# A change to a kernel

A Trainium2 kernel in raw Bass. Each change is traced through the code before it is run; then its result is given, and at the end why.

## The inputs

From the reference program:

~~~python
kernel_name = 'mk_adaln_attn_ffn_d1_seqx_r4_608ff7'
~~~

The reference program's inputs, by name, type and shape:

~~~text
x: float32 [64, 64, 512]
itok_B_0_7: int32 [64]
itok_B_0_6: int32 [64]
L0_cond_weights: float32 [8, 64, 64]
L0_attn_Wq: float32 [512, 2048]
L0_attn_Wk: float32 [512, 2048]
L0_attn_Wv: float32 [512, 2048]
L0_attn_Wb: float32 [512, 16]
L0_attn_bb: float32 [16]
L0_attn_Wg: float32 [512, 2048]
L0_attn_Wo: float32 [2048, 512]
L0_attn_qconv_w: float32 [2048, 4]
L0_attn_qconv_b: float32 [2048]
L0_attn_kconv_w: float32 [2048, 4]
L0_attn_kconv_b: float32 [2048]
L0_attn_qn_w: float32 [128]
L0_attn_qn_b: float32 [128]
L0_attn_kn_w: float32 [128]
L0_attn_kn_b: float32 [128]
L0_cond2_W: float32 [512, 512]
L0_cond2_A: float32 [8, 16, 512]
L0_cond2_Bm: float32 [8, 512, 16]
L0_cond2_scalings: float32 [8]
L0_ffn_weight: float32 [512, 512]
L0_ffn_bias: float32 [512]
~~~

## The kernel

This version passes the check below. Parts that the changes do not touch are left out, as marked.

~~~python
from contextlib import ExitStack
import concourse.bass as bass
from concourse import mybir
F32 = mybir.dt.float32
F32R = mybir.dt.float32r
BF16 = mybir.dt.bfloat16
I32 = mybir.dt.int32
ALU = mybir.AluOpType
ACT = mybir.ActivationFunctionType
AX = mybir.AxisListType
P = 128
LN_EPS = 1e-5
FFN_EPS = 1e-8
QB = 127.0
ROUND = 1.5 * 2.0**23
SPLIT_ORDER = [("o", 0), ("o", 1), ("o", 2), ("o", 3), ("q", 1), ("k", 1), ("g", 1), ("v", 0), ("v", 1),
# ... lines 17 to 23 stand in the diff
    H = Wb.shape[1]
    DK = Wq.shape[1] // H
    KC = D // P
    TOK = B * L
    GROUP = 1024
    HALF = 512
    GROUPS = TOK // GROUP
    TILES = GROUP // P
    HT = HALF // P
    ROWS = GROUP // L
    HROWS = HALF // L
    SET = 4
    SETS = H // SET
    UNITS = SET * 2
# ... lines 38 to 45 left out
               for n, w in (("q", Wq), ("k", Wk), ("g", Wg))}
    wv_parts = Wv.rearrange("(k p) (s c) -> s k p c", p=P, s=SETS)
# ... lines 48 to 53 stand in the diff
            return ctx.enter_context(nc.sbuf_tensor(name, shape, dt))
        def bank(name):
# ... lines 56 to 60 left out
        og_hi, og_lo = sb("og_hi", [P, SET, GROUP], F32R), sb("og_lo", [P, SET, GROUP], F32R)
        acc = sb("acc", [P, TILES, D])
        w_hi = {n: sb(f"w{n}_hi", [P, KC, P], F32R) for n in "qkg"}
        w_lo = {n: sb(f"w{n}_lo", [P, KC, P], F32R) for n in "qkg"}
# ... lines 65 to 72 stand in the diff
        ident_bf = sb("ident_bf", [P, P], BF16)
# ... lines 74 to 80 stand in the diff
        bb_col = sb("bb_col", [H, 1])
        ad_scale = sb("ad_scale", [P, B])
        subj_row = sb("subj_row", [1, B], I32)
        cond_pair = sb("cond_pair", [P, TILES, P])
        beta_tok = sb("beta_tok", [P, TILES, H])
# ... lines 86 to 127 stand in the diff
            return (g * SETS + s) * n + (k + begins_at.get(name, 0))
        def of_group(name, g, n, k):
            return g * n + (k + begins_at.get(name, 0))
# ... lines 131 to 150 left out
            eng.sem_inc(S["passed"], 1)
# ... lines 152 to 156 left out
        def _(sp):
# ... lines 158 to 167 left out
            for i, (cw, cb) in enumerate(((qconv_w, qconv_b), (kconv_w, kconv_b))):
                for s in range(SETS):
                    sp.dma_start(conv_tab[:, s, i, :, 0:4], cw.rearrange("(s j p) t -> s p j t", s=SETS, p=P)[s]
                                 ).then_inc(S["setup_in"], 16)
                    sp.dma_start(conv_tab[:, s, i, :, 4:5], cb.rearrange("(s j p o) -> s p j o", s=SETS, p=P, o=1)[s]
                                 ).then_inc(S["setup_in"], 16)
            for n, w, b in (("q", qn_w, qn_b), ("k", kn_w, kn_b)):
# ... lines 175 to 181 stand in the diff
            sp.dma_start(v[:, 3, 64:65], scalings.rearrange("(n o u) -> n o u", o=1, u=1).broadcast_to([NAD, RANK, 1])
                         ).then_inc(S["setup_in"], 16)
            sp.wait_ge(S["setup_ev"], 4)
            for t in range(KC):
                sp.dma_start(w2t_rows[t * P:(t + 1) * P, :], og_src[:, t, :]).then_inc(S["w2t_out"], 16)
            sp.wait_ge(S["setup_act"], 4)
# ... lines 188 to 198 stand in the diff
                sp.dma_start(raw_slot(name, c), set_src(name, j, 0)).then_inc(S[f"raw_in{c % RAW_SLOTS}"], 16)
            with sp.Fori(0, GROUPS) as g:
                sp.wait_ge(S["pv"], of_set("pv", g, 0, UNITS, 0))
# ... lines 202 to 211 left out
                for u in range(2):
                    sp.wait_ge(S["keep_done"], of_group("keep_done", g, 4, 2 * u + 2))
                    sp.dma_start(keep_rows[:, bass.ds(g * GROUP + u * HALF, HALF)], r["qk"[u]][0:H, :]
                                 ).then_inc(S["keep_out"], 16)
                with sp.Fori(0, SETS) as s:
                    nxt = (s + 1) % SETS
# ... lines 218 to 231 stand in the diff
                                     ).then_inc(S[f"raw_in{(NFIRST + c) % RAW_SLOTS}"], 16)
                for c in range(KC):
# ... lines 234 to 239 stand in the diff
            for i in range(2):
                sp.wait_ge(S[f"out_done{i}"], 16 * GROUPS * TILES // 2)
        @block.gpsimd
        def _(pool):
# ... lines 244 to 270 left out
            with pool.Fori(0, GROUPS) as g:
                with pool.Fori(0, SETS) as s:
# ... lines 273 to 278 left out
                    def split_next(first, last):
                        for c in range(first, last):
# ... lines 281 to 286 left out
                            else:
                                used = 2 * j if j else UNITS
# ... lines 289 to 294 stand in the diff
                            nc.gpsimd.tensor_scalar(r[x_][:], r[x_][:], ln[x_][:, 2:3], ln[x_][:, 1:2],
                                                    ALU.mult, ALU.add).then_inc(S[f"aff_{x_}"], 1)
# ... lines 297 to 315 stand in the diff
                    split("o", c, block_no(g, SETS, c + 1), NFIRST + c, slot_loads(g, SETS, c))
                for i in range(TILES):
                    pool.wait_ge(S["scaled"], of_group("scaled", g, TILES, i + 1))
                    t = gt[i % 2]
                    nc.gpsimd.tensor_tensor(t[:], t[:], bias_b[:], ALU.add).then_inc(S["out_ready"], 1)
                    pool.wait_ge(S["out_ready"], of_group("out_ready", g, TILES, i + 1))
                    nc.gpsimd.tensor_tensor(t[:], t[:], acc[:, i, :], ALU.add).then_inc(S["bias_added"], 1)
        @block.vector
        def _(dve):
            raise_own(dve, "dve")
            count = [0]
            def step(ins):
                count[0] += 1
                ins.then_inc(S["setup_dve"], 1)
                dve.wait_ge(S["setup_dve"], count[0])
# ... lines 331 to 352 left out
            for t in range(KC):
                f = acc[:, KC + t, :]
                step(V.tensor_scalar(f, f, st[:, 6, t:t + 1], ROUND, ALU.mult, ALU.add))
            for t in range(KC):
# ... lines 357 to 371 stand in the diff
            dve.wait_ge(S["setup_pe"], 10)
            for t in range(KC):
                V.tensor_copy(tern[:, :, t * P:(t + 1) * P],
                              h_banks[t][:].bitcast(BF16)[:, 0:D].rearrange("p (k c) -> p k c", k=KC)
# ... lines 376 to 378 left out
            with dve.Fori(0, GROUPS) as g:
# ... lines 380 to 383 left out
                for u in range(2):
                    dve.wait_ge(S["beta_done"], of_group("beta_done", g, 2, u + 1))
                    row = r["qk"[u]][0:H, :]
                    V.tensor_scalar(row, y["qk"[u]][0:H, :], -1.0, 1.0, ALU.mult, ALU.add).then_inc(S["keep_done"], 1)
                    dve.wait_ge(S["keep_done"], of_group("keep_done", g, 4, 2 * u + 1))
                    V.memset(rows8(row)[:, :, 0:1], 0.0).then_inc(S["keep_done"], 1)
                dve.wait_ge(S["beta_t"], of_group("beta_t", g, 1, 1))
                V.tensor_copy(beta_tok[:].rearrange("p i h -> p (i h)"), m0[:, 0:TILES * H]).then_inc(S["beta_tok_done"], 1)
                with dve.Fori(0, SETS) as s:
# ... lines 393 to 407 stand in the diff
                        yy, pp = rows8(y[x_][:]), rows8(pj[x_][:])
                        for k in range(1, 4):
# ... lines 410 to 418 left out
                    def evacuate_v(i):
                        dve.wait_ge(S["v_mm"], of_set("v_mm", g, s, TILES, i + 1))
                        if i == 0:
                            dve.wait_ge(S["pv"], of_set("pv", g, s, UNITS, 0))
                            dve.wait_ge(S["beta_tok_done"], of_group("beta_tok_done", g, 1, 1))
                        bt = beta_tok[:, i, bass.ds(s * SET, SET)].rearrange("p (h o) -> p h o", o=1).broadcast_to([P, SET, P])
                        V.tensor_tensor(v[:, i, :].rearrange("p (h c) -> p h c", h=SET),
                                        gen[i % 2][:].rearrange("p (h c) -> p h c", h=SET), bt, ALU.mult
                                        ).then_inc(S["v_ev"], 1)
                    def weigh(n):
                        dve.wait_ge(S["scores"], of_set("scores", g, s, UNITS, n + 1))
# ... lines 430 to 436 stand in the diff
                        dve.wait_ge(S["gated"], of_set("gated", g, s, UNITS, n + 1))
                        V.tensor_tensor(t[:], m1[:], t[:], ALU.mult).then_inc(S["og_done"], 1)
                        dve.wait_ge(S["og_done"], of_set("og_done", g, s, UNITS, n + 1))
                        V.tensor_copy(hi, t[:]).then_inc(S["oghi_done"], 1)
                        dve.wait_ge(S["oghi_done"], of_set("oghi_done", g, s, UNITS, n + 1))
                        V.tensor_tensor(lo, t[:], hi.bitcast(F32), ALU.subtract).then_inc(S["oglo_done"], 1)
                    def scan(n):
                        dve.wait_ge(S[f"keep_in{n % 2}"], of_set(f"keep_in{n % 2}", g, s, UNITS // 2 * 16, 16 * (n // 2 + 1)))
                        dve.wait_ge(S["pv"], of_set("pv", g, s, UNITS, n))
                        V.tensor_tensor_scan(decay[:], keep[:, n % 2, :], ident4[:].rearrange("p a b -> p (a b)"),
                                             0.0, ALU.mult, ALU.add).then_inc(S["scanned"], 1)
                    def accumulate(i):
# ... lines 449 to 473 stand in the diff
                    for i in range(HT, TILES):
                        accumulate(i)
# ... lines 476 to 491 left out
                def quantize(u):
# ... lines 493 to 515 left out
                    for i in range(HT):
                        no = HT * u + i
                        a = r["q"] if i % 2 else r["k"]
                        V.tensor_scalar(a[:], h_banks[i][:], st[:, 7, i:i + 1], QB, ALU.mult, ALU.min).then_inc(S["qa"], 1)
                        dve.wait_ge(S["qa"], of_group("qa", g, TILES, no + 1))
                        V.tensor_scalar(a[:], a[:], -QB, ROUND, ALU.max, ALU.add).then_inc(S["qb"], 1)
# ... lines 522 to 537 stand in the diff
                quantize(0)
                scale_out(0)
# ... lines 540 to 543 left out
        def _(act):
            raise_own(act, "act")
            A = nc.scalar
# ... lines 547 to 550 left out
            with act.Fori(0, GROUPS) as g:
# ... lines 552 to 555 left out
                for u in range(2):
                    act.wait_ge(S["z_mm"], of_group("z_mm", g, 2, u + 1))
                    A.activation(y["qk"[u]][0:H, :], h_banks[2 + u][0:H, :], ACT.Sigmoid, bias=bb_col[:]
                                 ).then_inc(S["beta_done"], 1)
                with act.Fori(0, SETS) as s:
# ... lines 561 to 577 stand in the diff
                                     bias=conv[:, i, j, 4:5]).then_inc(S[f"tap0_{x_}"], 1)
                    def silus(x_, n):
                        act.wait_ge(S[f"tap_{x_}"], of_set(f"tap_{x_}", g, s, UNITS * 3, 3 * n + 3))
                        A.activation(s_hi[x_][:], y[x_][:], ACT.Silu).then_inc(S[f"shi_{x_}"], 1)
                        act.wait_ge(S[f"shi_{x_}"], of_set(f"shi_{x_}", g, s, UNITS, n + 1))
# ... lines 583 to 604 stand in the diff
                    for i in range(HT * u, HT * u + HT):
                        act.wait_ge(S["x2_t"], of_group("x2_t", g, TILES, i + 1))
                        A.activation(og_hi[:, :, i * P:(i + 1) * P], gen[i % 2][:].rearrange("p (k c) -> p k c", k=KC),
# ... lines 608 to 619 left out
                def turned(u):
                    for i in range(HT):
                        no = HT * u + i
# ... lines 623 to 630 stand in the diff
                turned(0)
                row_stats(1)
                turned(1)
        @block.tensor
        def _(pe):
            raise_own(pe, "pe")
            T = nc.tensor
            def three(psum, pairs, start=True, stop=True):
                last = None
                for n, (lh, ll, rh, rl) in enumerate(pairs):
                    for m, (a, b) in enumerate(((lh, rh), (lh, rl), (ll, rh))):
                        last = T.matmul(psum, a, b, start=start and n == 0 and m == 0,
                                        stop=stop and n == len(pairs) - 1 and m == 2)
                return last
            pe.wait_ge(S["setup_in"], 16 * SETUP_LOADS)
            pe.wait_ge(S["setup_dve"], 7)
            for k in range(KC):
# ... lines 648 to 651 left out
                for t in range(KC):
                    mm = T.transpose(gen[k % 2][:, t * P:(t + 1) * P], acc[:, t, k * P:(k + 1) * P], ident[:])
                mm.then_inc(S["setup_pe"], 1)
            for k in range(KC):
                mm = T.transpose(m0[:, k * P:(k + 1) * P], v[:, 0, k * P:(k + 1) * P], ident[:])
            mm.then_inc(S["setup_pe"], 1)
            for k in range(KC):
                mm = T.transpose(m1[:, k * P:(k + 1) * P], v[:, 1, k * P:(k + 1) * P], ident[:])
# ... lines 660 to 666 stand in the diff
                mm.then_inc(S["setup_pe"], 1)
            pe.wait_ge(S["setup_ev"], 8)
            pe.wait_ge(S["setup_dve"], SETUP_DVE)
            with pe.Fori(0, GROUPS) as g:
                pe.wait_ge(S["cond_in"], of_group("cond_in", g, 16 * ROWS, 16 * ROWS))
                pe.wait_ge(S["xqt_ev"], of_group("xqt_ev", g, TILES, 0))
                for i in range(TILES):
# ... lines 674 to 676 left out
                    for k in range(KC):
                        mm = T.matmul(gen[i % 2][:, k * P:(k + 1) * P], v[:, i, k * P:(k + 1) * P],
# ... lines 679 to 686 left out
                for u in range(2):
# ... lines 688 to 691 left out
                    for i in range(HT):
                        no = HT * u + i
                        mm = T.transpose(m0[:, no * H:(no + 1) * H], y["qk"[u]][0:H, i * P:(i + 1) * P],
                                         ident[0:H, 0:H])
                mm.then_inc(S["beta_t"], 1)
                with pe.Fori(0, SETS) as s:
                    def variance(n):
# ... lines 699 to 709 stand in the diff
                            c = SPLIT_ORDER.index((x_, j)) + 1 if j else {"q": -2, "k": -1, "g": 0}[x_]
                            pe.wait_ge(S["w_split"], block_no(g, s, c))
                        if x_ == "q":
                            pe.wait_ge(S["gated"], of_set("gated", g, s, UNITS, n))
                        elif x_ == "k":
                            pe.wait_ge(S["tap_k"], of_set("tap_k", g, s, UNITS * 3, 3 * n))
                        else:
                            pe.wait_ge(S["tap_q"], of_set("tap_q", g, s, UNITS * 3, 3 * n + 3))
                        three(pj[x_][:], [(w_hi[x_][:, k, :], w_lo[x_][:, k, :], ht_hi[:, k, cols], ht_lo[:, k, cols])
                                          for k in range(KC)]).then_inc(S[f"proj_{x_}"], 1)
                    def values(i):
# ... lines 721 to 727 stand in the diff
                        three(gen[i % 2][:], [(ht_hi[:, k, cols], ht_lo[:, k, cols], w_hi["v"][:, k, :], w_lo["v"][:, k, :])
# ... lines 729 to 748 stand in the diff
                            mm = T.matmul(m1[:, cols], v[:, HT * (n % 2) + i, (n // 2) * P:(n // 2 + 1) * P],
                                          decay[:, cols], start=True, stop=True)
                        mm.then_inc(S["pv"], 1)
                    def project_out(i):
                        if i == 0:
                            pe.wait_ge(S["w_split"], block_no(g, s, 4))
# ... lines 755 to 784 stand in the diff
                    for i in range(HT, TILES):
                        project_out(i)
                def turn_x2(u):
                    for i in range(HT * u, HT * u + HT):
# ... lines 789 to 792 left out
                        for k in range(KC):
                            mm = T.transpose(gen[i % 2][:, k * P:(k + 1) * P], acc[:, i, k * P:(k + 1) * P], ident[:])
                        mm.then_inc(S["x2_t"], 1)
# ... lines 796 to 802 stand in the diff
                def dense(u):
                    if u == 0:
                        pe.wait_ge(S["w_split"], block_no(g, SETS, KC))
                        pe.wait_ge(S["gated"], of_set("gated", g, SETS, UNITS, 0))
                    for i in range(HT):
# ... lines 808 to 810 left out
                        cols = slice(u * HALF + i * P, u * HALF + (i + 1) * P)
# ... lines 812 to 814 left out
                    for i in range(HT):
                        cols = slice(i * P, (i + 1) * P)
                        three(h_banks[i][:], [(s_hi["q"][:, cols], s_lo["q"][:, cols], b_hi[:], b_lo[:])],
                              start=False).then_inc(S["h_mm"], 1)
                def ffn(u):
                    def turn(i):
                        no = HT * u + i
                        pe.wait_ge(S["quant"], of_group("quant", g, TILES, no + 1))
                        pe.wait_ge(S["x2_lo"], of_group("x2_lo", g, TILES, TILES))
                        if no >= 2:
# ... lines 825 to 831 stand in the diff
                        pe.wait_ge(S["xqt_ev"], of_group("xqt_ev", g, TILES, no + 1))
# ... lines 833 to 839 stand in the diff
                    for i in range(HT):
# ... lines 841 to 873 left out
~~~

## The check

Each version is built for the chip and then run in the instruction-level simulator with its race detector on. The run must end, and the outputs must be finite and agree with the reference within bounds. A version can fail by a data race, a semaphore race, a deadlock, NaN or inf, wrong values, a read of memory that it has not written, or a refusal by the build. The simulator fills memory that was never written with NaN and refuses most reads of bytes that still belong to an earlier tile. The race detector takes semaphore waits and drains, with what follows from them, as order. Queue order serves between TensorE's matmuls and transposes, except in the row-tile case below; on another engine it does not order a compute instruction's write after an earlier compute instruction's read, whatever the distance. It also counts as data races, when nothing orders them, two engines on one PSUM bank and 32-partition quadrant, reads included; two matmuls from different row tiles of one tiling mode into one bank and quadrant; and two Pool instructions in which different Q7 cores both read or both write the same 16 partitions, the cores being counted from each operand's start partition. A wait on an engine's compute instruction covers its earlier compute instructions. Most reads of SBUF or PSUM bytes last written under another tensor's name are refused, padding included.

## Change 1, to the kernel above

~~~diff
--- before.py
+++ after.py
@@ -17,7 +17,7 @@
                ("q", 2), ("k", 2), ("g", 2), ("v", 2), ("v", 3), ("q", 3), ("k", 3), ("g", 3),
                ("q", 0), ("k", 0), ("g", 0)]
 FIRST_BLOCKS = [("v", 0), ("v", 1), ("v", 2), ("v", 3), ("q", 0), ("k", 0), ("g", 0)]
-RAW_SLOTS = 4
+RAW_SLOTS = 2
 def adaln_attn_ffn(nc, x, subjects, adapters, cond_w, Wq, Wk, Wv, Wb, bb, Wg, Wo, qconv_w, qconv_b,
                    kconv_w, kconv_b, qn_w, qn_b, kn_w, kn_b, W2, A2, B2, scalings, ffn_w, ffn_b, out):
     B, L, D = x.shape
@@ -48,6 +48,7 @@
     wo_rows = Wo.rearrange("(s j p) d -> s j p d", s=SETS, j=SET)
     keep_rows = nc.dram_tensor("keep_rows", [H, TOK], F32).ap()
     w2t_rows = nc.dram_tensor("w2t_rows", [D, D], F32).ap()
+    lora_parts = nc.dram_tensor("lora_parts", [4, P, D], F32).ap()
     gamma_row = nc.dram_tensor("gamma_row", [D], F32).ap()
     with ExitStack() as ctx:
         def sb(name, shape, dt=F32):
@@ -65,8 +66,6 @@
         w_hi["v"], w_lo["v"] = sb("wv_hi", [P, KC, D], F32R), sb("wv_lo", [P, KC, D], F32R)
         w_hi["o"], w_lo["o"] = sb("wo_hi", [P, SET, D], F32R), sb("wo_lo", [P, SET, D], F32R)
         raw = sb("raw", [P, RAW_SLOTS, D])
-        a_hi, a_lo = sb("a_hi", [P, KC, P], F32R), sb("a_lo", [P, KC, P], F32R)
-        b_hi, b_lo = sb("b_hi", [P, D], F32R), sb("b_lo", [P, D], F32R)
         wb_hi, wb_lo = sb("wb_hi", [P, KC, P], F32R), sb("wb_lo", [P, KC, P], F32R)
         tern = sb("tern", [P, KC, D], BF16)
         ident = sb("ident", [P, P])
@@ -74,7 +73,6 @@
         ident4 = sb("ident4", [P, HT, P])
         center = sb("center", [P, P], F32R)
         mean = sb("mean", [P, P], F32R)
-        gamma_b, bias_b = sb("gamma_b", [P, D]), sb("bias_b", [P, D])
         conv_tab = sb("conv_tab", [P, SETS, 2, SET, 5])
         conv = sb("conv", [P, 2, SET, 5])
         ln = {"q": sb("ln_q", [P, 3]), "k": sb("ln_k", [P, 3])}
@@ -86,42 +84,50 @@
         y = {n: sb(f"y_{n}", [P, HALF]) for n in "qk"}
         s_hi = {n: sb(f"s_hi_{n}", [P, HALF], F32R) for n in "qk"}
         s_lo = {n: sb(f"s_lo_{n}", [P, HALF], F32R) for n in "qk"}
+        c_ = {n: sb(f"c_{n}", [P, HALF]) for n in "qk"}
+        sq_hi = {n: sb(f"sq_hi_{n}", [P, HALF], F32R) for n in "qk"}
+        sq_lo = {n: sb(f"sq_lo_{n}", [P, HALF], F32R) for n in "qk"}
         r = {n: sb(f"r_{n}", [P, HALF]) for n in "qk"}
+        t_ = {n: sb(f"t_{n}", [P, HALF]) for n in "qk"}
         keep = sb("keep", [P, 2, HALF])
         decay = sb("decay", [P, HALF])
-        gt = [sb("gt0", [P, HALF]), sb("gt1", [P, HALF])]
-        xq = sb("xq", [P, 2, D], BF16)
-        xqt = sb("xqt", [P, 2, KC, P], BF16)
+        gt = [sb(f"gt{i}", [P, HALF]) for i in range(3)]
+        gamma_b, bias_b = c_["q"], c_["k"]
+        a_hi, a_lo = (t[:].rearrange("p (k c) -> p k c", k=KC) for t in (sq_hi["q"], sq_lo["q"]))
+        b_hi, b_lo = sq_hi["k"], sq_lo["k"]
+        xq = [decay[:, :].bitcast(BF16)[:, i * D:(i + 1) * D] for i in range(2)]
+        xqt = [keep[:, i, :].bitcast(BF16)[:, 0:D] for i in range(2)]
         st = sb("st", [P, 12, HT])
         og_src = v[:, 4:8, :]
         eps_ln = sb("eps_ln", [P, 1])
-        SETUP_LOADS = 2 * KC + 1 + KC + 4 * SETS + 4 + 1 + 1 + 1 + 2
+        SETUP_LOADS = 2 * KC + 1 + KC + 4 * SETS + 4 + 1 + 1 + 2
         SETUP_DVE = 33
         pj = {"q": bank("pj_q"), "k": bank("pj_k")}
         pj["g"] = pj["q"]
         cen = {"q": bank("cen_q"), "k": bank("cen_k")}
         m0, m1 = bank("m0"), bank("m1")
-        var = {"q": m0, "k": m1}
         gen = [bank("gen0"), bank("gen1")]
+        var = {"q": gen[0], "k": gen[1]}
+        wo_banks = [cen["q"], cen["k"]]
         h_banks = [pj["q"], pj["k"], cen["q"], cen["k"]]
-        names = """passed setup_in wb_in gamma_out gamma_in w2t_out setup_pool setup_dve setup_act setup_pe setup_ev
-            x_in cond_in acc_in keep_out raw_in0 raw_in1 raw_in2 raw_in3
+        names = """passed setup_in wb_in gamma_out lora_out lora_in rows_in w2t_out setup_pool setup_dve setup_act setup_pe setup_ev
+            x_in cond_in acc_in keep_out raw_in0 raw_in1
             keep_in0 keep_in1 out_done0 out_done1
             conv_ready w_hi_done w_split aff_q aff_k sqlo_q sqlo_k bias_added out_ready
             ht_mm ht_hi_done ht_lo_done z_mm beta_done keep_done beta_t beta_tok_done
             proj_q proj_k proj_g cen_q cen_k var_q var_k scores pv v_mm o_mm
-            tap0_q tap0_k shi_q shi_k silu_q silu_k sqhi_q sqhi_k sq_q sq_k rs_q rs_k r2_q r2_k gated
+            tap0_q tap0_k shi_q shi_k silu_q silu_k sqhi_q sqhi_k sq_q sq_k cc_q cc_k rs_q rs_k r2_q r2_k gated
             tap_q tap_k slo_q slo_k t2_q t2_k u_q u_k n_q n_k v_ev scanned weighed og_done oghi_done
             oglo_done acc_done
             x2_t x2_hi x2_lo xa_mm xam xam_hi xam_lo w2_mm h_mm ssq absmax small seed quant qa qb xq_t xqt_ev
             ffn_mm scaled""".split()
         S = {n: sem(n) for n in names}
         RAISED = {
-            "pe": ["ht_mm", "pv", "h_mm", "o_mm"],
+            "pe": ["ht_mm", "pv", "h_mm", "o_mm", "ffn_mm"],
             "dve": ["quant", "scaled", "tap_q", "tap_k", "acc_done", "scanned", "oglo_done", "weighed", "og_done",
-                    "u_q", "u_k", "n_q", "n_k"],
-            "act": ["xqt_ev", "gated"],
-            "pool": ["bias_added"],
+                    "t2_q", "t2_k", "slo_q", "slo_k", "n_q"],
+            "act": ["xqt_ev", "gated", "cc_q", "cc_k"],
+            "pool": ["bias_added", "n_k", "sqlo_q", "sqlo_k"],
         }
         begins_at = {name: 1 for group in RAISED.values() for name in group}
         def of_set(name, g, s, n, k):
@@ -175,7 +181,6 @@
                 sp.dma_start(ln[n][:, 0:1], w.rearrange("(p o) -> p o", o=1)).then_inc(S["setup_in"], 16)
                 sp.dma_start(ln[n][:, 1:2], b.rearrange("(p o) -> p o", o=1)).then_inc(S["setup_in"], 16)
             sp.dma_start(bb_col[:], bb.rearrange("(p o) -> p o", o=1)).then_inc(S["setup_in"], 16)
-            sp.dma_start(bias_b[:], ffn_b.rearrange("(o d) -> o d", o=1).broadcast_to([P, D])).then_inc(S["setup_in"], 16)
             sp.dma_start(subj_row[:], subjects.rearrange("(o b) -> o b", o=1)).then_inc(S["setup_in"], 16)
             sp.dma_start(v[:, 3, 0:B].bitcast(I32), adapters.rearrange("(o b) -> o b", o=1).broadcast_to([P, B])
                          ).then_inc(S["setup_in"], 16)
@@ -188,11 +193,13 @@
             sp.wait_ge(S["setup_dve"], 15)
             sp.dma_start(gamma_row.rearrange("(t p) -> p t", p=P), st[:, 1, :]).then_inc(S["gamma_out"], 16)
             sp.wait_ge(S["gamma_out"], 16)
-            sp.dma_start(gamma_b[:], gamma_row.rearrange("(o d) -> o d", o=1).broadcast_to([P, D])).then_inc(S["gamma_in"], 16)
             sp.wait_ge(S["w2t_out"], 16 * KC)
             sp.wait_ge(S["setup_pe"], 10)
             sp.wait_ge(S["setup_dve"], SETUP_DVE)
             sp.wait_ge(S["setup_ev"], 8)
+            for i, t in enumerate((sq_hi["q"], sq_lo["q"], sq_hi["k"], sq_lo["k"])):
+                sp.dma_start(lora_parts[i], t[:].bitcast(F32)).then_inc(S["lora_out"], 16)
+            sp.wait_ge(S["lora_out"], 64)
             for c, (name, j) in enumerate(FIRST_BLOCKS):
                 if c >= RAW_SLOTS:
                     sp.wait_ge(S["w_split"], c - RAW_SLOTS + 1)
@@ -218,14 +225,15 @@
                     def load_keep(n):
                         sp.wait_ge(S["scanned"], of_set("scanned", g, s, UNITS, max(n - 1, 0)))
                         if n == 0:
+                            sp.wait_ge(S["ffn_mm"], of_group("ffn_mm", g, TILES, 0))
                             sp.wait_ge(S["keep_out"], of_group("keep_out", g, 32, 32))
                         row = keep_rows[bass.ds(s * SET + n // 2, 1), bass.ds(g * GROUP + (n % 2) * HALF, HALF)]
                         sp.dma_start(keep[:, n % 2, :], row.broadcast_to([P, HALF])).then_inc(S[f"keep_in{n % 2}"], 16)
                     load_keep(0)
                     load_keep(1)
                     for c, (name, j) in enumerate(SPLIT_ORDER):
-                        if c in (4, 7, 9, 12, 14, 16):
-                            load_keep({4: 2, 7: 3, 9: 4, 12: 5, 14: 6, 16: 7}[c])
+                        for n in {7: (2,), 9: (3,), 12: (4,), 14: (5,), 17: (6, 7)}.get(c, ()):
+                            load_keep(n)
                         ahead = name == "v" or j == 0 and name in "qkg"
                         sp.wait_ge(S["w_split"], block_no(g, s, c - RAW_SLOTS + 1))
                         sp.dma_start(raw_slot(name, NFIRST + c), set_src(name, j, nxt if ahead else s)
@@ -234,6 +242,13 @@
                     sp.wait_ge(S["w_split"], block_no(g, SETS, c - RAW_SLOTS + 1))
                     sp.dma_start(raw_slot("o", NFIRST + c), w2t_rows[c * P:(c + 1) * P, :]
                                  ).then_inc(S[f"raw_in{(NFIRST + c) % RAW_SLOTS}"], 16)
+                for i, t in enumerate((sq_hi["q"], sq_lo["q"], sq_hi["k"], sq_lo["k"])):
+                    n = "qk"[i // 2]
+                    sp.wait_ge(S[f"var_{n}"], of_set(f"var_{n}", g, SETS, UNITS, 0))
+                    sp.dma_start(t[:].bitcast(F32), lora_parts[i]).then_inc(S["lora_in"], 16)
+                for n, (t, row) in {"q": (gamma_b, gamma_row), "k": (bias_b, ffn_b)}.items():
+                    sp.wait_ge(S[f"n_{n}"], of_set(f"n_{n}", g, SETS, UNITS, 0))
+                    sp.dma_start(t[:], row.rearrange("(o d) -> o d", o=1).broadcast_to([P, D])).then_inc(S["rows_in"], 16)
                 for i in range(TILES):
                     sp.wait_ge(S["bias_added"], of_group("bias_added", g, TILES, i + 1))
                     sp.dma_start(out_rows[g, i], gt[i % 2][:]).then_inc(S[f"out_done{i % 2}"], 16)
@@ -289,6 +304,8 @@
                                 pool.wait_ge(S[f"proj_{name}"], of_set(f"proj_{name}", g, s, UNITS, used))
                             split(name, j, block_no(g, s, c + 1), NFIRST + c, slot_loads(g, s, c))
                     def affine(n):
+                        pool.wait_ge(S["u_k"], of_set("u_k", g, s, UNITS, n + 1))
+                        nc.gpsimd.tensor_tensor(r["k"][:], c_["k"][:], r["k"][:], ALU.mult).then_inc(S["n_k"], 1)
                         for x_ in "qk":
                             pool.wait_ge(S[f"n_{x_}"], of_set(f"n_{x_}", g, s, UNITS, n + 1))
                             passed(pool)
@@ -297,19 +314,23 @@
                     def square_lo(x_, n):
                         pool.wait_ge(S[f"sqhi_{x_}"], of_set(f"sqhi_{x_}", g, s, UNITS, n + 1))
                         pool.wait_ge(S[f"sq_{x_}"], of_set(f"sq_{x_}", g, s, UNITS, n + 1))
-                        nc.gpsimd.tensor_tensor(s_lo[x_][:], y[x_][:], s_hi[x_][:].bitcast(F32), ALU.subtract
+                        nc.gpsimd.tensor_tensor(sq_lo[x_][:], y[x_][:], sq_hi[x_][:].bitcast(F32), ALU.subtract
                                                 ).then_inc(S[f"sqlo_{x_}"], 1)
                     early = {0: (0, 2), 1: (2, 6), 2: (7, 9), 3: (9, 11), 4: (12, 14), 5: (14, 16), 7: (17, 19)}
                     late = {1: (6, 7), 3: (11, 12), 5: (16, 17), 7: (19, 20)}
                     for n in range(UNITS):
                         if n:
-                            affine(n - 1)
+                            square_lo("q", n - 1)
+                            square_lo("k", n - 1)
+                        if n > 1:
+                            affine(n - 2)
                         if n in early:
                             split_next(*early[n])
-                        square_lo("q", n)
-                        square_lo("k", n)
                         if n in late:
                             split_next(*late[n])
+                    square_lo("q", UNITS - 1)
+                    square_lo("k", UNITS - 1)
+                    affine(UNITS - 2)
                     affine(UNITS - 1)
                 for c in range(KC):
                     pool.wait_ge(S["o_mm"], of_set("o_mm", g, SETS, TILES, 0))
@@ -357,15 +378,13 @@
                 f = acc[:, KC + t, :]
                 step(V.tensor_scalar(f, f, ROUND, 1.0, ALU.subtract, ALU.min))
             for t in range(KC):
-                step(V.tensor_scalar(xqt[:, t % 2, :, :].rearrange("p k c -> p (k c)") if t < 2 else xq[:, t % 2, :],
-                                     acc[:, KC + t, :], -1.0, None, ALU.max))
+                step(V.tensor_scalar(xqt[t] if t < 2 else xq[t % 2], acc[:, KC + t, :], -1.0, None, ALU.max))
             for t in range(KC):
                 dve.wait_ge(S["setup_pe"], t + 1)
                 V.tensor_copy(og_src[:, t, :], gen[t % 2][:]).then_inc(S["setup_ev"], 1)
             dve.wait_ge(S["setup_pe"], 5)
-            step(V.tensor_copy(a_hi[:].rearrange("p k c -> p (k c)"), m0[:]))
-            step(V.tensor_tensor(a_lo[:].rearrange("p k c -> p (k c)"), m0[:],
-                                 a_hi[:].rearrange("p k c -> p (k c)").bitcast(F32), ALU.subtract))
+            step(V.tensor_copy(sq_hi["q"][:], m0[:]))
+            step(V.tensor_tensor(sq_lo["q"][:], m0[:], sq_hi["q"][:].bitcast(F32), ALU.subtract))
             dve.wait_ge(S["setup_pe"], 6)
             step(V.tensor_copy(b_hi[:], m1[:]))
             step(V.tensor_tensor(b_lo[:], m1[:], b_hi[:].bitcast(F32), ALU.subtract))
@@ -393,15 +412,14 @@
                     def inverse_std(n):
                         for x_ in "qk":
                             dve.wait_ge(S[f"r2_{x_}"], of_set(f"r2_{x_}", g, s, UNITS, n + 1))
-                            V.scalar_tensor_tensor(out=y[x_][:], in0=var[x_][:], scalar=LN_EPS, in1=y[x_][:],
+                            V.scalar_tensor_tensor(out=t_[x_][:], in0=var[x_][:], scalar=LN_EPS, in1=t_[x_][:],
                                                    op0=ALU.add, op1=ALU.mult).then_inc(S[f"t2_{x_}"], 1)
                         for x_ in "qk":
                             dve.wait_ge(S[f"t2_{x_}"], of_set(f"t2_{x_}", g, s, UNITS, n + 1))
-                            V.scalar_tensor_tensor(out=r[x_][:], in0=y[x_][:], scalar=3.0, in1=r[x_][:],
+                            V.scalar_tensor_tensor(out=r[x_][:], in0=t_[x_][:], scalar=3.0, in1=r[x_][:],
                                                    op0=ALU.subtract, op1=ALU.mult).then_inc(S[f"u_{x_}"], 1)
-                        for x_ in "qk":
-                            dve.wait_ge(S[f"u_{x_}"], of_set(f"u_{x_}", g, s, UNITS, n + 1))
-                            V.tensor_tensor(r[x_][:], cen[x_][:], r[x_][:], ALU.mult).then_inc(S[f"n_{x_}"], 1)
+                        dve.wait_ge(S["u_q"], of_set("u_q", g, s, UNITS, n + 1))
+                        V.tensor_tensor(r["q"][:], c_["q"][:], r["q"][:], ALU.mult).then_inc(S["n_q"], 1)
                     def taps(x_, n):
                         j, i = n // 2, "qk".index(x_)
                         dve.wait_ge(S[f"tap0_{x_}"], of_set(f"tap0_{x_}", g, s, UNITS, n + 1))
@@ -430,7 +448,7 @@
                         dve.wait_ge(S["scanned"], of_set("scanned", g, s, UNITS, n + 1))
                         V.tensor_tensor(decay[:], m0[:], decay[:], ALU.mult).then_inc(S["weighed"], 1)
                     def gate_out(n):
-                        t = gt[n % 2]
+                        t = gt[n % 3]
                         hi = og_hi[:, n // 2, (n % 2) * HALF:(n % 2 + 1) * HALF]
                         lo = og_lo[:, n // 2, (n % 2) * HALF:(n % 2 + 1) * HALF]
                         dve.wait_ge(S["pv"], of_set("pv", g, s, UNITS, n + 1))
@@ -449,25 +467,29 @@
                         dve.wait_ge(S["o_mm"], of_set("o_mm", g, s, TILES, i + 1))
                         if i == 0:
                             dve.wait_ge(S["acc_in"], of_group("acc_in", g, 16 * TILES, 16 * TILES))
-                        V.tensor_tensor(acc[:, i, :], acc[:, i, :], gen[i % 2][:], ALU.add).then_inc(S["acc_done"], 1)
+                        V.tensor_tensor(acc[:, i, :], acc[:, i, :], wo_banks[i % 2][:], ALU.add).then_inc(S["acc_done"], 1)
                     dve.wait_ge(S["conv_ready"], of_set("conv_ready", g, s, 1, 1))
                     for n in range(UNITS):
-                        if n:
-                            inverse_std(n - 1)
+                        if n > 1:
+                            inverse_std(n - 2)
                         taps("q", n)
                         silu_lo("q", n)
                         taps("k", n)
                         silu_lo("k", n)
-                        if n < 2:
-                            for i in range(HT):
-                                evacuate_v(HT * n + i)
+                        if n == 0:
+                            for i in range(TILES):
+                                evacuate_v(i)
+                        if n > 1:
+                            weigh(n - 2)
+                            gate_out(n - 2)
                         if n:
-                            weigh(n - 1)
-                            gate_out(n - 1)
-                        scan(n)
-                    accumulate(0)
+                            scan(n - 1)
+                    inverse_std(UNITS - 2)
+                    weigh(UNITS - 2)
+                    gate_out(UNITS - 2)
+                    scan(UNITS - 1)
                     inverse_std(UNITS - 1)
-                    for i in range(1, HT):
+                    for i in range(HT):
                         accumulate(i)
                     weigh(UNITS - 1)
                     gate_out(UNITS - 1)
@@ -522,16 +544,17 @@
                         dve.wait_ge(S["qb"], of_group("qb", g, TILES, no + 1))
                         if no >= 2:
                             dve.wait_ge(S["xq_t"], of_group("xq_t", g, TILES, no - 1))
-                        V.tensor_scalar(xq[:, i % 2, :], a[:], ROUND, None, ALU.subtract).then_inc(S["quant"], 1)
+                        V.tensor_scalar(xq[i % 2], a[:], ROUND, None, ALU.subtract).then_inc(S["quant"], 1)
                 def scale_out(u):
                     for i in range(HT):
                         no = HT * u + i
                         dve.wait_ge(S["ffn_mm"], of_group("ffn_mm", g, TILES, no + 1))
+                        if no == 0:
+                            dve.wait_ge(S["rows_in"], of_group("rows_in", g, 32, 32))
                         if no >= 2:
                             dve.wait_ge(S[f"out_done{no % 2}"], of_group(f"out_done{no % 2}", g, 8 * TILES, 16 * (no // 2)))
                         V.scalar_tensor_tensor(out=gt[no % 2][:], in0=(m0, m1)[no % 2][:], scalar=st[:, 8 + u, i:i + 1],
                                                in1=gamma_b[:], op0=ALU.mult, op1=ALU.mult).then_inc(S["scaled"], 1)
-                dve.wait_ge(S["gamma_in"], 16)
                 x2_low(0)
                 adapt(0)
                 x2_low(1)
@@ -561,17 +584,19 @@
                     def seed(n):
                         for x_ in "qk":
                             act.wait_ge(S[f"var_{x_}"], of_set(f"var_{x_}", g, s, UNITS, n + 1))
+                            if n:
+                                act.wait_ge(S["scores"], of_set("scores", g, s, UNITS, n))
                             if n == 0:
                                 act.wait_ge(S["keep_out"], of_group("keep_out", g, 32, 32))
                             A.activation(r[x_][:], var[x_][:], ACT.Abs_reciprocal_sqrt, bias=eps_ln[:]
                                          ).then_inc(S[f"rs_{x_}"], 1)
                         for x_ in "qk":
                             act.wait_ge(S[f"rs_{x_}"], of_set(f"rs_{x_}", g, s, UNITS, n + 1))
-                            A.activation(y[x_][:], r[x_][:], ACT.Square).then_inc(S[f"r2_{x_}"], 1)
+                            A.activation(t_[x_][:], r[x_][:], ACT.Square).then_inc(S[f"r2_{x_}"], 1)
                     def first_tap(x_, n):
                         i, j = "qk".index(x_), n // 2
                         act.wait_ge(S[f"proj_{x_}"], of_set(f"proj_{x_}", g, s, UNITS, n + 1))
-                        act.wait_ge(S[f"u_{x_}"], of_set(f"u_{x_}", g, s, UNITS, n))
+                        act.wait_ge(S[f"sqlo_{x_}"], of_set(f"sqlo_{x_}", g, s, UNITS, n))
                         if n == 0:
                             act.wait_ge(S["keep_done"], of_group("keep_done", g, 4, 4))
                         A.activation(y[x_][:], pj[x_][:], ACT.Identity, scale=conv[:, i, j, 3:4],
@@ -583,22 +608,28 @@
                         A.activation(y[x_][:], y[x_][:], ACT.Silu).then_inc(S[f"silu_{x_}"], 1)
                     def squares(x_, n):
                         act.wait_ge(S[f"cen_{x_}"], of_set(f"cen_{x_}", g, s, UNITS, n + 1))
-                        A.activation(s_hi[x_][:], cen[x_][:], ACT.Square).then_inc(S[f"sqhi_{x_}"], 1)
+                        if n:
+                            act.wait_ge(S[f"var_{x_}"], of_set(f"var_{x_}", g, s, UNITS, n))
+                        A.activation(sq_hi[x_][:], cen[x_][:], ACT.Square).then_inc(S[f"sqhi_{x_}"], 1)
                         A.activation(y[x_][:], cen[x_][:], ACT.Square).then_inc(S[f"sq_{x_}"], 1)
+                        act.wait_ge(S[f"n_{x_}"], of_set(f"n_{x_}", g, s, UNITS, n))
+                        if n == 0:
+                            act.wait_ge(S["bias_added"], of_group("bias_added", g, TILES, 0))
+                        A.activation(c_[x_][:], cen[x_][:], ACT.Identity).then_inc(S[f"cc_{x_}"], 1)
                     def gate(n):
                         act.wait_ge(S["proj_g"], of_set("proj_g", g, s, UNITS, n + 1))
-                        act.wait_ge(S["oglo_done"], of_set("oglo_done", g, s, UNITS, max(n - 1, 0)))
-                        A.activation(gt[n % 2][:], pj["g"][:], ACT.Silu).then_inc(S["gated"], 1)
+                        act.wait_ge(S["oglo_done"], of_set("oglo_done", g, s, UNITS, max(n - 2, 0)))
+                        A.activation(gt[n % 3][:], pj["g"][:], ACT.Silu).then_inc(S["gated"], 1)
                     act.wait_ge(S["conv_ready"], of_set("conv_ready", g, s, 1, 1))
                     for n in range(UNITS):
-                        if n:
-                            seed(n - 1)
                         first_tap("q", n)
                         silus("q", n)
                         first_tap("k", n)
                         silus("k", n)
+                        gate(n)
+                        if n:
+                            seed(n - 1)
                         squares("q", n)
-                        gate(n)
                         squares("k", n)
                     seed(UNITS - 1)
                 def x2_high(u):
@@ -623,8 +654,7 @@
                         act.wait_ge(S["xq_t"], of_group("xq_t", g, TILES, no + 1))
                         if no >= 2:
                             act.wait_ge(S["ffn_mm"], of_group("ffn_mm", g, TILES, no - 1))
-                        A.activation(xqt[:, i % 2, :, :], gen[i % 2][:].bitcast(BF16)[:, 0:D]
-                                     .rearrange("p (k c) -> p k c", k=KC), ACT.Identity).then_inc(S["xqt_ev"], 1)
+                        A.activation(xqt[i % 2], gen[i % 2][:].bitcast(BF16)[:, 0:D], ACT.Identity).then_inc(S["xqt_ev"], 1)
                 x2_high(0)
                 x2_high(1)
                 row_stats(0)
@@ -660,7 +690,7 @@
             mm.then_inc(S["setup_pe"], 1)
             pe.wait_ge(S["setup_dve"], 29)
             for t in range(KC):
-                src = xqt[:, t % 2, :, :].rearrange("p k c -> p (k c)") if t < 2 else xq[:, t % 2, :]
+                src = xqt[t] if t < 2 else xq[t % 2]
                 for k in range(KC):
                     mm = T.transpose(h_banks[t][:].bitcast(BF16)[:, k * P:(k + 1) * P], src[:, k * P:(k + 1) * P],
                                      ident_bf[:])
@@ -699,11 +729,10 @@
                         for x_ in "qk":
                             pe.wait_ge(S[f"sqhi_{x_}"], of_set(f"sqhi_{x_}", g, s, UNITS, n + 1))
                             pe.wait_ge(S[f"sqlo_{x_}"], of_set(f"sqlo_{x_}", g, s, UNITS, n + 1))
-                            pe.wait_ge(S["weighed" if x_ == "q" else "og_done"], of_set("weighed" if x_ == "q" else "og_done", g, s, UNITS, n))
-                            if n == 0:
-                                pe.wait_ge(S["beta_tok_done"], of_group("beta_tok_done", g, 1, 1))
-                            T.matmul(var[x_][:], mean[:], s_hi[x_][:], start=True, stop=False)
-                            T.matmul(var[x_][:], mean[:], s_lo[x_][:], start=False, stop=True).then_inc(S[f"var_{x_}"], 1)
+                            pe.wait_ge(S["v_ev"], of_set("v_ev", g, s, TILES, TILES))
+                            pe.wait_ge(S[f"t2_{x_}"], of_set(f"t2_{x_}", g, s, UNITS, n))
+                            T.matmul(var[x_][:], mean[:], sq_hi[x_][:], start=True, stop=False)
+                            T.matmul(var[x_][:], mean[:], sq_lo[x_][:], start=False, stop=True).then_inc(S[f"var_{x_}"], 1)
                     def project(x_, n):
                         j, cols = n // 2, slice((n % 2) * HALF, (n % 2 + 1) * HALF)
                         if n == 0 or n % 2 == 0:
@@ -721,7 +750,7 @@
                         if i == 0:
                             pe.wait_ge(S["w_split"], block_no(g, s, -3))
                         if i < 2:
-                            pe.wait_ge(S["acc_done"], of_set("acc_done", g, s, TILES, 0))
+                            pe.wait_ge(S[f"t2_{'qk'[i]}"], of_set(f"t2_{'qk'[i]}", g, s, UNITS, 0))
                         else:
                             pe.wait_ge(S["v_ev"], of_set("v_ev", g, s, TILES, i - 1))
                         cols = slice(i * P, (i + 1) * P)
@@ -729,20 +758,25 @@
                                               for k in range(KC)]).then_inc(S["v_mm"], 1)
                     def centre(x_, n):
                         pe.wait_ge(S[f"slo_{x_}"], of_set(f"slo_{x_}", g, s, UNITS, n + 1))
-                        pe.wait_ge(S[f"n_{x_}"], of_set(f"n_{x_}", g, s, UNITS, n))
+                        pe.wait_ge(S[f"cc_{x_}"], of_set(f"cc_{x_}", g, s, UNITS, n))
                         if n == 0:
+                            pe.wait_ge(S["acc_done"], of_set("acc_done", g, s, TILES, 0))
                             pe.wait_ge(S["beta_done"], of_group("beta_done", g, 2, 2))
                         T.matmul(cen[x_][:], center[:], s_hi[x_][:], start=True, stop=False)
                         T.matmul(cen[x_][:], center[:], s_lo[x_][:], start=False, stop=True).then_inc(S[f"cen_{x_}"], 1)
                     def score(n):
                         pe.wait_ge(S["aff_q"], of_set("aff_q", g, s, UNITS, n + 1))
                         pe.wait_ge(S["aff_k"], of_set("aff_k", g, s, UNITS, n + 1))
+                        pe.wait_ge(S["weighed"], of_set("weighed", g, s, UNITS, n))
+                        if n == 0:
+                            pe.wait_ge(S["beta_tok_done"], of_group("beta_tok_done", g, 1, 1))
                         for i in range(HT):
                             cols = slice(i * P, (i + 1) * P)
                             mm = T.matmul(m0[:, cols], r["k"][:, cols], r["q"][:, cols], start=True, stop=True)
                         mm.then_inc(S["scores"], 1)
                     def attend(n):
                         pe.wait_ge(S["weighed"], of_set("weighed", g, s, UNITS, n + 1))
+                        pe.wait_ge(S["og_done"], of_set("og_done", g, s, UNITS, n))
                         pe.wait_ge(S["v_ev"], of_set("v_ev", g, s, TILES, HT * (n % 2 + 1)))
                         for i in range(HT):
                             cols = slice(i * P, (i + 1) * P)
@@ -755,30 +789,31 @@
                         if i % HT == 0:
                             pe.wait_ge(S["oglo_done"], of_set("oglo_done", g, s, UNITS, UNITS - 1 + i // HT))
                         if i < 2:
-                            pe.wait_ge(S["v_ev"], of_set("v_ev", g, s, TILES, TILES))
+                            pe.wait_ge(S[f"cc_{'qk'[i]}"], of_set(f"cc_{'qk'[i]}", g, s, UNITS, UNITS))
                         else:
                             pe.wait_ge(S["acc_done"], of_set("acc_done", g, s, TILES, i - 1))
                         cols = slice(i * P, (i + 1) * P)
-                        three(gen[i % 2][:], [(og_hi[:, j, cols], og_lo[:, j, cols], w_hi["o"][:, j, :], w_lo["o"][:, j, :])
+                        three(wo_banks[i % 2][:], [(og_hi[:, j, cols], og_lo[:, j, cols], w_hi["o"][:, j, :], w_lo["o"][:, j, :])
                                               for j in range(SET)]).then_inc(S["o_mm"], 1)
                     for n in range(UNITS):
+                        project("q", n)
+                        project("k", n)
                         if n:
                             variance(n - 1)
-                        project("q", n)
-                        project("k", n)
-                        if n < 2:
-                            for i in range(HT):
-                                values(HT * n + i)
+                        if n == 0:
+                            for i in range(TILES):
+                                values(i)
+                        project("g", n)
+                        if n > 1:
+                            score(n - 2)
                         centre("q", n)
-                        if n:
-                            score(n - 1)
-                        project("g", n)
                         centre("k", n)
-                        if n:
-                            attend(n - 1)
-                    project_out(0)
+                        if n > 1:
+                            attend(n - 2)
                     variance(UNITS - 1)
-                    for i in range(1, HT):
+                    score(UNITS - 2)
+                    attend(UNITS - 2)
+                    for i in range(HT):
                         project_out(i)
                     score(UNITS - 1)
                     attend(UNITS - 1)
@@ -796,7 +831,9 @@
                 def adapter_down(u):
                     cols = slice(u * HALF, (u + 1) * HALF)
                     pe.wait_ge(S["x2_lo"], of_group("x2_lo", g, TILES, HT * (u + 1)))
-                    if u:
+                    if u == 0:
+                        pe.wait_ge(S["lora_in"], of_group("lora_in", g, 64, 64))
+                    else:
                         pe.wait_ge(S["scaled"], of_group("scaled", g, TILES, HT * u))
                     three(m0[:], [(a_hi[:, k, :], a_lo[:, k, :], og_hi[:, k, cols], og_lo[:, k, cols])
                                   for k in range(KC)]).then_inc(S["xa_mm"], 1)
@@ -825,7 +862,7 @@
                             pe.wait_ge(S["xqt_ev"], of_group("xqt_ev", g, TILES, no - 1))
                         for k in range(KC):
                             mm = T.transpose(gen[i % 2][:].bitcast(BF16)[:, k * P:(k + 1) * P],
-                                             xq[:, i % 2, k * P:(k + 1) * P], ident_bf[:])
+                                             xq[i % 2][:, k * P:(k + 1) * P], ident_bf[:])
                         mm.then_inc(S["xq_t"], 1)
                     def product(i):
                         no = HT * u + i
@@ -833,7 +870,7 @@
                         if no >= 2:
                             pe.wait_ge(S["scaled"], of_group("scaled", g, TILES, no - 1))
                         for k in range(KC):
-                            mm = T.matmul((m0, m1)[no % 2][:], xqt[:, i % 2, k, :], tern[:, k, :],
+                            mm = T.matmul((m0, m1)[no % 2][:], xqt[i % 2][:, k * P:(k + 1) * P], tern[:, k, :],
                                           start=(k == 0), stop=(k == KC - 1))
                         mm.then_inc(S["ffn_mm"], 1)
                     turn(0)
~~~

### Trace

1. Hunks in order.
- `RAW_SLOTS` goes from 4 to 2. `lora_parts` is added in DRAM. `a_*`, `b_*`, `gamma_b`, `bias_b`, `xq` and `xqt` lose their own storage.
- New tensors are `c_`, `sq_hi`, `sq_lo`, `t_` and a third `gt`. Aliases: gamma/bias on `c_`, LoRA on `sq_*`, `xq` on `decay`, `xqt` on `keep`.
- `var` moves to gen0/gen1, and the Wo products move to the cen banks. `RAISED` and the semaphore names change.
- SP: one setup load fewer, LoRA spill and reload, row reloads, `load_keep` at c=7, 9, 12, 14, 17.
- Pool: takes over `n_k`, writes `sq_lo`, runs `affine` two units late.
- DVE: `t_`, delayed `inverse_std`/`weigh`/`scan`, all `evacuate_v` at n=0.
- Act: new waits, the `c_` copy, and `gate` before `seed`. PE: reordered loop and new waits.

2. Space and names. Removed per partition: raw 4096, a 4096, b 4096, gamma/bias 4096, xq/xqt 4096, in all 20480 bytes. Added: c 4096, sq_hi 4096, sq_lo 4096, t 4096, gt 2048, in all 18432. The total shrinks by 2048. `decay` holds 2048 bytes, which is two bf16 rows of 512; each `keep` half holds one in its first 1024 bytes. Every alias is a view of one tensor, so the written name matches the read name.

3. Raw ring. Are two static slots consistent? Each set has 20 blocks and each group 4*20+4=84, both even, so `(NFIRST+c) % 2` stays fixed. The load of c waits `block_no(g,s,c-1)`, meaning block c-2 is split. The bodies of `raw_slot` and `slot_loads` are left out.

4. Setup. `SETUP_LOADS` drops by one with the removed bias load. SP waits `SETUP_DVE`, `setup_pe` 10 and `setup_ev` 8 before spilling, then `lora_out` 64 before any raw load. Engine writes to `sq_*` need projections, hence `w_split`, hence those raw loads; they follow the spill. The same chain orders keep and decay after the setup transposes.

5. Raised semaphores. Waits with count zero now exist on `t2_*`, `cc_*`, `sqlo_*`, `n_*` and `ffn_mm`. Each is raised by the engine that increments it: dve, act, pool, pool for `n_k` and dve for `n_q`, pe. `u_*` leaves the list and is now waited only with n+1. `begins_at` enters through the helpers.

6. Is `c_` read before its copy is done? DVE `inverse_std(n)` waits `r2` n+1. Act issues `seed(n)` after `squares(n)`, so that wait covers `cc`. Pool's product waits `u_k`, which inherits it. The reverse direction: `squares(n)` waits `n_x` count n before overwriting `c_`.

7. Could that last wait deadlock? In iteration n Act runs `seed(n-1)`, then `squares("q",n)`, which needs inverse(n-1), first in DVE iteration n+1. DVE must first finish `gate_out(n-2)` and `scan(n-1)`. These need `attend(n-2)`; PE issues it after `centre("k",n)`, which needs only `cc_k` count n from iteration n-1 beside its `slo_k` count n+1, which DVE gives in iteration n ahead of `gate_out(n-2)`. Inverse(n-1) then needs `r2` from `seed(n-1)`, already issued. For k, `n_k` comes from `affine(n-1)` in Pool iteration n+1, behind `square_lo("k",n)`. That needs `sqhi_k` and `sq_k`, which Act issues before its `n_k` wait. No cycle here.

8. Seeds. `seed(n)` waits `scores` n, so `score(n-1)` has read `r`, and through `aff` and `u` both `t_` and `r` are free. PE issues score(n-1) in iteration n+1 before the centres, while Act reaches seed(n) in iteration n+1 after `gate(n+1)`; `project("g",n+1)` precedes the score. It proceeds. At n=0 the `var` increment covers the previous set's last score, earlier on PE.

9. SP, keep and Pool splits. Before c=7 SP needs `scanned` 1, from DVE iteration 1; Pool splits c=7 in iteration 2. Before c=9 it needs 2, from DVE iteration 2, with `affine(0)` ahead of the splits of Pool iteration 2. Before c=12 it needs 3 (iteration 3), before c=14 it needs 4 (iteration 4). Before c=17 it needs 5 then 6, from iterations 5 and 6, while the split is in Pool iteration 7. Scan(6) in DVE iteration 7 finds keep 6 loaded. Pool iteration 1 splits q1, k1 and g1 after proj count 2; PE's `variance(0)`, which stands before `project("g",1)`, needs `square_lo(0)`, issued first. Pool iteration 7 has the same shape with `square_lo(6)`.

10. Tail. PE `variance(7)` needs `sqlo` 8 and `t2` 7. Pool issues `square_lo(7)` before `affine(6)`, and DVE issues inverse(6) first. Then score(6), weigh(6), attend(6), gate_out(6), scan(7). Act `seed(7)` gets scores 7, so inverse(7) runs. `project_out(0)` needs `oglo` 7 and cc_q 8, both available; project_out(2) needs acc_done 1, and the accumulates follow inverse(7). The chain ends.

11. PSUM. gen: `values(0)` and `values(1)` wait all previous `t2`, which follows Act's read through `r2`; `variance` waits `v_ev` 8 and `t2` n. Accumulate(0) follows inverse(7), so later users waiting on the accumulate find gen free; the waits inside `turn_x2` are left out. cen: centre waits `cc` n and at n=0 `acc_done`; project_out waits cc count 8. m0 is guarded by `weighed`, m1 by `og_done`. The Trainium skill's PSUM page makes two engines on one bank and quadrant a collision, reads included; Act and DVE both read gen, but `t2` waits `r2`, after the Act read.

12. gt. `gate(n)` writes n%3, last used by unit n-3, and waits `oglo` count n-2. At n=0 it waits all eight of the previous set. The guard against the output DMA of gt0/gt1 in the next group is not printed and is not altered by the diff.

13. Group end. `lora_in` overwrites `sq_*` after all `var`, which implies `sqlo` and its reads. PE waits 64, the total of four DMAs, so no partial count can meet it; the DMA page warns about shared semaphores, and full totals avoid that. The rows load after all `n_q` and `n_k`; DVE waits 32 before the first scale, Pool inherits through `scaled`. The next group's `c_` write waits `bias_added`, and `sq_hi` waits `cen`, later on PE than the last `b_hi` read. `keep` reload waits `ffn_mm` and `xq` reuse of `decay` follows `pv`.

14. Operands. `n_k` on Pool uses SBUF only. The reload DMA uses F32 on both sides, so no cast; the stored values came from F32R writes. Whether a builder check objects to an F32R operand filled through an F32 view is not shown.

15. Weighing. No printed fault stands. The riskiest new access is the `c_` overwrite in `squares`, closed by `act.wait_ge(S[f"n_{x_}"], ...)`, whose possible cycle step 7 clears. Remaining doubt lies in the unprinted slot helpers and the long wait chain. The forecast is a pass.

Verdict before the run: it passes the check (chance of passing: 77 in 100).

### Result

The version passed the check.

## Why change 1 passed

A near version deadlocked:

~~~text
DeadlockException: Deadlock detected!
simulate(): machine quiescent with 9 timeline(s) still parked — deadlock:
  Core 0: PE waits for DVE, DVE waits for PE.
  The program has branches, so an instruction said to be still to come may never run.
  Core 0: PE is stuck at I-3258 (Matmult, kernel.py:762): t2_q (Sem172) is 2 and must be >= 3. DVE I-1683 (TensorScalarPtr, kernel.py:414) adds 1 on each pass of its loop, and DVE is stuck in that loop at I-1716; 7 more instructions would add to it.
[cut]
~~~

From that version to this one (the hunks that bear on the fault; 7 others are left out):

~~~diff
--- before.py
+++ after.py
@@ -106,7 +106,8 @@
         pj["g"] = pj["q"]
         cen = {"q": bank("cen_q"), "k": bank("cen_k")}
-        var = cen
         m0, m1 = bank("m0"), bank("m1")
         gen = [bank("gen0"), bank("gen1")]
+        var = {"q": gen[0], "k": gen[1]}
+        wo_banks = [cen["q"], cen["k"]]
         h_banks = [pj["q"], pj["k"], cen["q"], cen["k"]]
         names = """passed setup_in wb_in gamma_out lora_out lora_in rows_in w2t_out setup_pool setup_dve setup_act setup_pe setup_ev
@@ -729,5 +730,6 @@
                             pe.wait_ge(S[f"sqhi_{x_}"], of_set(f"sqhi_{x_}", g, s, UNITS, n + 1))
                             pe.wait_ge(S[f"sqlo_{x_}"], of_set(f"sqlo_{x_}", g, s, UNITS, n + 1))
-                            pe.wait_ge(S[f"cc_{x_}"], of_set(f"cc_{x_}", g, s, UNITS, n + 1))
+                            pe.wait_ge(S["v_ev"], of_set("v_ev", g, s, TILES, TILES))
+                            pe.wait_ge(S[f"t2_{x_}"], of_set(f"t2_{x_}", g, s, UNITS, n))
                             T.matmul(var[x_][:], mean[:], sq_hi[x_][:], start=True, stop=False)
                             T.matmul(var[x_][:], mean[:], sq_lo[x_][:], start=False, stop=True).then_inc(S[f"var_{x_}"], 1)
@@ -757,6 +759,7 @@
                     def centre(x_, n):
                         pe.wait_ge(S[f"slo_{x_}"], of_set(f"slo_{x_}", g, s, UNITS, n + 1))
-                        pe.wait_ge(S[f"t2_{x_}"], of_set(f"t2_{x_}", g, s, UNITS, n))
+                        pe.wait_ge(S[f"cc_{x_}"], of_set(f"cc_{x_}", g, s, UNITS, n))
                         if n == 0:
+                            pe.wait_ge(S["acc_done"], of_set("acc_done", g, s, TILES, 0))
                             pe.wait_ge(S["beta_done"], of_group("beta_done", g, 2, 2))
                         T.matmul(cen[x_][:], center[:], s_hi[x_][:], start=True, stop=False)
~~~

It could most easily have broken at the PE wait that frees the bank `centre` overwrites. `attend(n-2)` stands after both centres in PE iteration n. DVE needs its `pv` in `gate_out(n-2)` before `inverse_std(n-1)`, the first call of iteration n+1.

The near version had `var = cen`, so `centre` waited `t2_{x_}` count n. With `t2_q` starting at 1, "is 2 and must be >= 3" is `centre("q", 2)` needing `inverse_std(1)`, which belongs to DVE iteration 3. DVE is likely held at I-1716 by `gate_out(0)`'s wait on `pv`; the message does not name that semaphore. `attend(0)` stands behind the blocked centre, which fits "PE waits for DVE, DVE waits for PE".

Here variance has the gen banks, and `centre` waits `pe.wait_ge(S[f"cc_{x_}"], of_set(f"cc_{x_}", g, s, UNITS, n))`, an Act copy from iteration n-1. The `t2` wait moved into `variance`. In iteration 2, `variance(1)` needs value 2, which `inverse_std(0)` gives at the head of DVE iteration 2. The rule, from code and message: an in-order engine must not wait for a result that depends on its own later instruction.

The trace in hindsight. Step 7 decided it: `attend(n-2)` comes "after `centre("k",n)`, which needs only `cc_k` count n", beside the `slo_k` that DVE gives in the same iteration. That is the edge on which the near version hung. Step 10 rightly follows the tail as far as project_out(2) and the accumulates, with `t2` 7 for `variance(7)`. One gap: the `t2` wait of `variance` was traced only at the tail and for bank safety, not inside the loop, where it also holds. Steps 3, 11 and 12 left points to unprinted lines, and step 14 left open the F32R operands filled through an F32 view; the pass settles these for the build and simulator only. Behaviour on a chip: not run.

To carry over. When software pipelining delays a consumer by another iteration, check each bank-free wait on an in-order engine: the awaited increment must not depend on an instruction that this engine issues later.
